# A change to a kernel

A Trainium2 kernel in raw Bass. Each change is traced through the code before it is run; then its result is given, and at the end why.

## The inputs

The reference program's inputs, by name, type and shape:

~~~text
L0_attn_a_x: float32 [1, 2048, 128]
L0_attn_a_W_K: float32 [16, 64, 128]
L0_attn_a_W_Q: float32 [16, 64, 128]
L0_attn_a_W_V: float32 [16, 64, 128]
L0_attn_a_W_O: float32 [128, 1024]
L0_attn_b_w_qkv: float32 [384, 128]
L0_attn_b_b_qkv: float32 [384]
L0_attn_b_w_out: float32 [128, 128]
L0_attn_b_b_out: float32 [128]
L0_ffn_w_red: float32 [128, 16]
L0_ffn_wg: float32 [8, 16]
L0_ffn_w1: float32 [8, 128, 512]
L0_ffn_b1: float32 [8, 512]
L0_ffn_w2: float32 [8, 512, 128]
L0_ffn_b2: float32 [8, 128]
~~~

## The kernel

This version passes the check below. Parts that the changes do not touch are left out, as marked.

~~~python
from contextlib import ExitStack
import concourse.bass as bass
from concourse import mybir
F32 = mybir.dt.float32
F32R = mybir.dt.float32r
BF16 = mybir.dt.bfloat16
I32 = mybir.dt.int32
U32 = mybir.dt.uint32
ALU = mybir.AluOpType
ACT = mybir.ActivationFunctionType
AX = mybir.AxisListType
P = 128
BANK = 512
# ... lines 14 to 17 left out
        self.T, self.D = x.shape[1], x.shape[2]
        self.H, self.DH = w_k.shape[0], w_k.shape[1]
        self.NT = self.T // P
        self.NC = self.T // BANK
        self.TPC = BANK // P
        self.PAIRS = self.H * self.DH // P
        self.HL = 16
        self.E, self.GD = w_g.shape
        self.FCH = w_1.shape[2] // P
        self.SLOTS = self.NT + self.E - 1
def make_identity(pool, tile, done, ready):
    pool.memset(tile, 0.0).then_inc(done, 1)
    pool.wait_ge(done, 1)
    pool.affine_select(out=tile, in_=tile, compare_op=ALU.not_equal, fill=1.0, base=0,
                       pattern=[[-1, P]], channel_multiplier=1).then_inc(ready, 1)
# ... lines 33 to 85 left out
        last = ("act", "exp", p, j) + score_steps(j)[-1]
# ... lines 87 to 121 left out
    for s, (_, after) in steps.items():
# ... lines 123 to 127 left out
    ended, running, banks, turns, last, now = set(), [], [], [None, None], None, 0.0
# ... lines 129 to 162 left out
def attention(nc, shp, keep, x_in, w_k, w_q, w_v, w_o, fetch):
    T, D, DH, NT, NC, TPC, PAIRS = shp.T, shp.D, shp.DH, shp.NT, shp.NC, shp.TPC, shp.PAIRS
    x, ident = keep["x"], keep["ident"]
# ... lines 166 to 181 left out
    with ExitStack() as ctx:
        def sb(name, shape, dt=F32):
            return ctx.enter_context(nc.sbuf_tensor("at_" + name, shape, dt))
        sems = []
        def sem(name):
            sems.append(nc.alloc_semaphore("at_" + name))
            return sems[-1]
        ps = [ctx.enter_context(nc.psum_tensor(f"at_ps{i}", [P, BANK], F32)) for i in range(8)]
# ... lines 190 to 193 left out
        mv = keep["mv"]
        rstd = sb("rstd", [P, NT])
# ... lines 196 to 200 left out
        xnT = early(T)
# ... lines 202 to 214 left out
        xn = prob[1][2][:, 0:NT * D].rearrange("p (t d) -> p t d", d=D)
# ... lines 216 to 218 left out
        gap, factor, part = sb("gap", [P, 2, 4, NC]), sb("factor", [P, 2, 4, NC]), sb("part", [P, 2, 4, NC])
# ... lines 220 to 223 left out
        s_xin, s_win = sem("s_xin"), [sem(f"s_win{i}") for i in range(4)]
        s_c0, s_c1, s_c2, s_const = sem("s_c0"), sem("s_c1"), sem("s_c2"), sem("s_const")
        s_stat, s_aggr, s_std, s_rstd, s_xn = (sem(n) for n in ("s_stat", "s_aggr", "s_std", "s_rstd", "s_xn"))
        s_setT, s_setcp = sem("s_setT"), sem("s_setcp")
        s_second = [sem(f"s_second{c}") for c in range(NC)]
        s_proj, s_hi, s_lo, s_vproj, s_v = sem("s_proj"), sem("s_hi"), sem("s_lo"), sem("s_vproj"), sem("s_v")
        s_score, s_max, s_exp = sem("s_score"), sem("s_max"), sem("s_exp")
        s_low, s_gap, s_factor, s_part, s_total, s_rinv = (sem(n) for n in ("s_low", "s_gap", "s_factor", "s_part", "s_total", "s_rinv"))
        s_scale, s_fix = sem("s_scale"), {e: sem("s_fix_" + e) for e in ("pool", "dve")}
        s_turn = [sem(f"s_turn{h}") for h in range(2)]
        s_probT = [sem(f"s_probT{h}") for h in range(2)]
        s_value, s_zT, s_o, s_add, s_add2 = sem("s_value"), sem("s_zT"), sem("s_o"), sem("s_add"), sem("s_add2")
        N_SET = 4 * PAIRS // TPC + NC
        with nc.Block() as block:
            @block.sync
            def _(sp):
# ... lines 240 to 251 left out
                sp.wait_ge(s_proj, 2 * NC * PAIRS)
                sp.wait_ge(s_vproj, NC * PAIRS)
# ... lines 254 to 258 left out
            def _(pool):
# ... lines 260 to 263 left out
                pool.affine_select(out=maskb[:, :], in_=maskb[:, :], compare_op=ALU.is_ge, fill=MASKED, base=0,
                                   pattern=[[-1, P]], channel_multiplier=1).then_inc(s_const, 1)
                for it in order["pool"]:
# ... lines 267 to 273 left out
                    elif kind == "weigh":
                        pool.wait_ge(s_factor, count_of["act", "factor", p, j])
                        pool.wait_ge(s_exp, count_of[("act", "exp", p, j) + score_steps(j)[-1]])
                        pool.tensor_tensor(part[:, k, :, 0:n], factor[:, k, :, 0:n], esum[:, k, :, 0:n], ALU.mult).then_inc(s_part, 1)
                    elif kind == "scale":
# ... lines 279 to 285 left out
                        else:
                            pool.tensor_tensor(scale[:, k, :, 0:n], factor[:, k, :, 0:n], share, ALU.mult).then_inc(s_scale, 1)
                    elif kind == "fix":
# ... lines 289 to 292 left out
                        pool.tensor_scalar(cols, cols, scale[:, k, u, c:c + 1], None, ALU.mult).then_inc(s_fix["pool"], 1)
            @block.vector
            def _(dve):
# ... lines 296 to 298 left out
                for t in range(NT):
                    dve.wait_ge(s_stat, t + 1)
                    dve.bn_aggr(mv[:, t, :], stats[:, t, :]).then_inc(s_aggr, 1)
                dve.wait_ge(s_std, 1)
                dve.reciprocal(rstd[:, :], rstd[:, :]).then_inc(s_rstd, 1)
                dve.wait_ge(s_rstd, 1)
                for t in range(NT):
                    dve.tensor_scalar(xn[:, t, :], x[:, t, :], mv[:, t, 0:1], rstd[:, t:t + 1],
                                      ALU.subtract, ALU.mult).then_inc(s_xn, 1)
                for it in order["dve"]:
                    kind, p = it[:2]
                    if kind == "max":
# ... lines 311 to 314 left out
                        score = ("score", p, j, i, h, c)
                        dve.wait_ge(s_score, count_of[("pe",) + score])
                        bank = ring[use_of[score] % RING][:, 0:width(j, i, c)]
                        dve.tensor_reduce(nmax[:, q % 2, 2 * i + h, c:c + 1], bank, AX.X, ALU.max, negate=True).then_inc(s_max, 1)
                    elif kind == "peak":
# ... lines 320 to 322 left out
                        dve.tensor_reduce(low[:, k, :], nmax[:, k, :, 0:n], AX.X, ALU.min).then_inc(s_low, 1)
                    elif kind == "total":
                        j = it[2]
                        n, k = chunks(j), place[p, j] % 2
                        if n == 1:
                            dve.wait_ge(s_exp, count_of[("act", "exp", p, j) + score_steps(j)[-1]])
                            dve.reciprocal(rinv[:, k, :].unsqueeze(2), esum[:, k, :, 0:1]).then_inc(s_rinv, 1)
                            continue
                        dve.wait_ge(s_part, count_of["pool", "weigh", p, j])
                        dve.tensor_reduce(total[:, k, :], part[:, k, :, 0:n], AX.X, ALU.add).then_inc(s_total, 1)
                        dve.wait_ge(s_total, count_of["pool", "weigh", p, j])
                        dve.reciprocal(rinv[:, k, :], total[:, k, :]).then_inc(s_rinv, 1)
# ... lines 335 to 341 left out
                    elif kind == "fix":
# ... lines 343 to 347 left out
                        dve.tensor_scalar(cols, cols, scale[:, k, u, c:c + 1], None, ALU.mult).then_inc(s_fix["dve"], 1)
                    elif kind == "add":
# ... lines 350 to 354 left out
                        rows = x[:, 2 * j:2 * j + 2, :]
                        o = ring[use_of["out", p, j] % RING][:, 0:2 * D]
                        dve.tensor_tensor(rows, o.rearrange("p (t d) -> p t d", d=D), rows, ALU.add).then_inc(s_add, 1)
# ... lines 358 to 379 left out
            def _(act):
                act.wait_ge(s_aggr, NT)
                act.activation(rstd[:, :], mv[:, :, 1], ACT.Sqrt, bias=keep["eps"][:, 0:1]).then_inc(s_std, 1)
# ... lines 383 to 385 left out
                for i in range(N_SET):
                    act.wait_ge(s_setT, i + 1)
                    act.activation(dst[i], ps[i % 8][:, :], ACT.Copy).then_inc(s_setcp, 1)
                act.activation(zT[0][:, 0:1], keep["eps"][:, 0:1], ACT.Exp)
                for it in order["act"]:
# ... lines 391 to 399 left out
                    elif kind == "factor":
# ... lines 401 to 403 left out
                        act.activation(factor[:, k, :, 0:n], gap[:, k, :, 0:n], ACT.Exp).then_inc(s_factor, 1)
# ... lines 405 to 436 left out
            def _(pe):
# ... lines 438 to 452 left out
                def free_bank(it):
# ... lines 454 to 462 left out
                    else:
                        pe.wait_ge(s_add, count_of[("dve", "add") + old[1:]])
                for it in order["pe"]:
# ... lines 466 to 493 left out
                    elif kind == "value":
# ... lines 495 to 500 left out
                        for g in run_of(j, end):
                            for h, b in ((0, 0), (1, 0), (1, 1), (0, 1)):
# ... lines 503 to 505 left out
                                part_of = slice(DH * h, DH * (h + 1))
# ... lines 507 to 510 left out
                    elif kind == "out":
# ... lines 512 to 519 left out
                    elif kind == "project":
                        _, _, c, i = it
                        free_bank(it)
                        pe.matmul(ring[use_of[it] % RING][:, :], wT["kq"[i]][:, p, :], xnT[:, c * BANK:(c + 1) * BANK],
                                  start=True, stop=True).then_inc(s_proj, 1)
                    elif kind == "vproject":
                        m = it[2]
                        free_bank(it)
                        for b in range(TPC):
                            t = m * TPC + b
                            last = pe.matmul(ring[use_of[it] % RING][:, b * P:(b + 1) * P], xnT[:, t * P:(t + 1) * P], wT["v"][:, p, :],
# ... lines 531 to 534 left out
def ffn(nc, shp, keep, tag, w_red, w_g, scratch_in, scratch_out, has_stats, out=None, beside=None):
    T, D, NT, NC, TPC = shp.T, shp.D, shp.NT, shp.NC, shp.TPC
    E, GD, FCH, SLOTS = shp.E, shp.GD, shp.FCH, shp.SLOTS
    x, ident, wall, gate = keep["x"], keep["ident"], keep["wall"], keep["gate"]
    W1, W2, B1, B2 = keep["wall_cols"]
    WCOLS = keep["wall"].shape[2]
    U, LOADED = 4, 8
    make_gate = has_stats
    with ExitStack() as ctx:
        def sb(name, shape, dt=F32):
            return ctx.enter_context(nc.sbuf_tensor(tag + name, shape, dt))
        sems = []
        def sem(name):
            sems.append(nc.alloc_semaphore(tag + name))
# ... lines 549 to 584 stand in the diff
        def ranks(c):
            return ps[6 + c % 2][:, 0:E * (TPC + 1)].rearrange("p (e t) -> p e t", t=TPC + 1)
        def in_turn(offsets, emit):
            for n in range(SLOTS + max(offsets.values())):
                for stage, off in offsets.items():
                    if 0 <= n - off < SLOTS:
                        emit(stage, n - off, (n - off) % U)
        def tiles_of(c):
            return range(TPC * c, TPC * (c + 1))
        with nc.Block() as block:
            @block.sync
            def _(sp):
                if make_gate:
                    sp.dma_start(wred[:, :], w_red).then_inc(s_gin, 16)
                    sp.dma_start(wg[:, :], w_g).then_inc(s_wg, 16)
                if beside:
                    beside["sync"](sp)
                sp.wait_ge(s_slot, 2)
                sp.wait_ge(s_scat, 16 * NT)
                for s in range(SLOTS):
                    k = s % LOADED
                    if s >= LOADED:
                        sp.wait_ge(s_ys, s - LOADED + 1)
                    row = sp.value_load(slot_row[0:1, s:s + 1], min_val=0, max_val=E * T + (E - 2) * P)
# ... lines 609 to 626 stand in the diff
                pool.wait_ge(keep["s_scratch"], keep["scratch_ready"])
# ... lines 628 to 634 stand in the diff
                    pool.indirect_dma_start(scratch_out[:, :], bass.IndirectOffsetOnAxis(ap=back[k][:, :], axis=0),
                                            ys[k][:, :], None).then_inc(s_store[k], 16)
            @block.vector
            def _(dve):
                links = [0]
                def link(ins):
                    links[0] += 1
                    ins.then_inc(s_chain, 1)
                    dve.wait_ge(s_chain, links[0])
                def gate_weights(c):
                    if c == 0:
                        dve.wait_ge(s_wg, 16)
                        link(dve.tensor_tensor(wg2[:, :], wg[:, :], wg[:, :], ALU.mult))
                        dve.tensor_reduce(wgs[:, :], wg2[:, :], AX.X, ALU.add).then_inc(s_wgsq, 1)
                    elif c == 1:
                        dve.wait_ge(s_wgr, 1)
                        link(dve.tensor_scalar(wgr[:, :], wgr[:, :], 1e-4, None, ALU.max))
                        link(dve.reciprocal(wgr[:, :], wgr[:, :]))
                        dve.tensor_scalar(wgn[:, :], wg[:, :], wgr[:, 0:1], None, ALU.mult).then_inc(s_wgn, 1)
                    elif c == 2:
                        dve.wait_ge(s_wgTp, 1)
                        dve.tensor_copy(wredT[:, :], gateT_ps[:, 0:D])
                        dve.tensor_copy(wgnT[:, :], gateT_ps[:, D:D + E]).then_inc(s_wgT, 1)
                    else:
                        dve.wait_ge(s_gateP, 1)
                        dve.tensor_copy(gate[:, :], gate_ps).then_inc(s_gate, 1)
                def statistics(c):
                    for t in tiles_of(c):
                        dve.bn_stats(stats[:, t, :], x[:, t, :]).then_inc(s_stat, 1)
                    for t in tiles_of(c):
                        dve.wait_ge(s_stat, t + 1)
                        dve.bn_aggr(mv[:, t, :], stats[:, t, :]).then_inc(s_aggr, 1)
                def norm(c):
                    rows = slice(TPC * c, TPC * (c + 1))
                    dve.wait_ge(s_std, c + 1)
# ... lines 670 to 676 stand in the diff
                    dve.wait_ge(s_lg, c + 1)
                    link(dve.tensor_reduce(lmax[:, rows], logits(c), AX.X, ALU.max))
                    dve.tensor_tensor(sub[:, rows, :], logits(c), lmax[:, rows].unsqueeze(2).to_broadcast([P, TPC, E]),
                                      ALU.subtract).then_inc(s_sub, 1)
                    dve.wait_ge(s_sub, c + 1)
                    link(dve.scalar_tensor_tensor(prio[:, rows, :], sub[:, rows, :], 0.0, keep["prio"][:, rows, :], ALU.is_ge, ALU.mult))
                    link(dve.tensor_reduce(best[:, rows], prio[:, rows, :], AX.X, ALU.max))
# ... lines 684 to 692 stand in the diff
                    statistics(0)
                    statistics(1)
                if make_gate:
                    for c in range(NC):
                        norm(c)
                        gate_weights(c)
                    choose(0)
                    for c in range(1, NC):
                        choose(c)
                        find_place(c - 1)
                else:
                    norm(0)
                    for c in range(1, NC):
                        norm(c)
                        if c + 1 < NC:
                            statistics(c + 1)
                        if c >= 2:
                            find_place(c - 2)
                        choose(c - 1)
                    find_place(NC - 2)
                    choose(NC - 1)
                find_place(NC - 1)
                count = ranks(NC - 1)[:, :, TPC:TPC + 1]
                link(dve.tensor_tensor(over[:, :, :], count.to_broadcast([P, E, NT]), keep["full"][:, :, :], ALU.is_gt))
                link(dve.tensor_reduce(tiles[:, :], over[:, :, :], AX.X, ALU.add))
                link(dve.tensor_tensor_scan(ends[:, :], keep["ones8"][:, :], tiles[:, :], 0.0, ALU.mult, ALU.add))
                dve.tensor_scalar(gain[:, :], tiles[:, :], -float(P), float(T), ALU.mult, ALU.add)
                link(dve.tensor_tensor(passed[:, :, :], keep["slots"][:, :, :], ends[0:1, :].unsqueeze(1).to_broadcast([1, SLOTS, E]), ALU.is_ge))
                link(dve.tensor_tensor(moved[:, :, :], passed[:, :, :], gain[0:1, :].unsqueeze(1).to_broadcast([1, SLOTS, E]), ALU.mult))
                link(dve.tensor_reduce(row_f[:, :], moved[:, :, :], AX.X, ALU.add))
# ... lines 723 to 736 stand in the diff
                        e = dve.value_load(slot_e[0:1, s:s + 1], min_val=0, max_val=E - 1)
                        dve.tensor_copy(wfix[k][:, :], wall[:, bass.ds(e, 1), :].rearrange("p a n -> p (a n)")).then_inc(s_w, 1)
                    elif stage == "xT":
                        dve.wait_ge(s_xsTp, s + 1)
# ... lines 741 to 758 stand in the diff
                    if not has_stats:
                        act.wait_ge(s_aggr, (c + 1) * TPC)
                    rows = slice(c * TPC, (c + 1) * TPC)
                    act.activation(rstd[:, rows], mv[:, rows, 1], ACT.Sqrt, bias=keep["eps"][:, 0:1]).then_inc(s_std, 1)
                    if make_gate and c == 1:
                        act.wait_ge(s_wgsq, 1)
                        act.activation(wgr[:, :], wgs[:, :], ACT.Sqrt).then_inc(s_wgr, 1)
                    if not make_gate and c:
                        act.wait_ge(s_xnTp, c)
                        act.activation(xnT[:, (c - 1) * BANK:c * BANK], ps[(c - 1) % 2][:, :], ACT.Copy).then_inc(s_xnT, 1)
                for c in range(0 if make_gate else NC - 1, NC):
                    act.wait_ge(s_xnTp, c + 1)
                    act.activation(xnT[:, c * BANK:(c + 1) * BANK], ps[c % 2][:, :], ACT.Copy).then_inc(s_xnT, 1)
                for c in range(NC):
                    act.wait_ge(s_sub, c + 1)
                    act.activation(ex[:, TPC * c:TPC * (c + 1), :], sub[:, TPC * c:TPC * (c + 1), :], ACT.Exp).then_inc(s_ex, 1)
                if beside:
                    beside["scalar"](act, ps[4])
                def emit(stage, s, k):
                    act.wait_ge(s_w, s + 1)
                    act.wait_ge(s_h, s + 1)
                    if s >= U:
                        act.wait_ge(s_y, s - U + 1)
                    for f in range(FCH):
                        last = act.activation(hT[k][:, f, :], ps[2 + s % 2][:, f * P:(f + 1) * P], ACT.Gelu,
                                              bias=wfix[k][:, B1.start + f:B1.start + f + 1])
                    last.then_inc(s_gelu, 1)
                in_turn({"gelu": 2}, emit)
            @block.tensor
            def _(pe):
                def turn(c):
                    if c >= 2:
# ... lines 791 to 797 stand in the diff
                    if c >= 2:
                        pe.wait_ge(s_sub, c - 1)
                    for t in tiles_of(c):
                        last = pe.matmul(logits(c)[:, t % TPC, :], xnT[:, t * P:(t + 1) * P], gate[:, :], start=True, stop=True)
                    last.then_inc(s_lg, 1)
                def rank(c):
                    pe.wait_ge(s_hot, c + 1)
                    if c >= 2:
                        pe.wait_ge(s_pos, c - 1)
                    pe.matmul(ranks(c), keep["all"][0:1, :], keep["region"][:, :, :], start=True, stop=False)
                    for d in range(c):
                        for t in range(TPC):
                            pe.matmul(ranks(c), keep["all"][:, :], onehot[:, d, :, t:t + 1].to_broadcast([P, E, TPC + 1]), start=False, stop=False)
                    for t in range(TPC):
                        pe.matmul(ranks(c)[:, :, t:t + 1], keep["before"][:, :], onehot[:, c, :, t:t + 1], start=False, stop=False)
                        last = pe.matmul(ranks(c)[:, :, t + 1:TPC + 1], keep["all"][:, :], onehot[:, c, :, t:t + 1].to_broadcast([P, E, TPC - t]),
# ... lines 814 to 816 left out
                if make_gate:
                    pe.wait_ge(s_gin, 16)
                    pe.transpose(gateT_ps[:, 0:D], wred[:, :], ident[:, :])
                    pe.wait_ge(s_wgn, 1)
                    pe.transpose(gateT_ps[:, D:D + E], wgn[:, :], ident[0:E, 0:E]).then_inc(s_wgTp, 1)
# ... lines 822 to 827 left out
                    for c in range(NC):
# ... lines 829 to 831 left out
                else:
                    for c in range(1, NC):
# ... lines 834 to 836 left out
                    score_experts(NC - 1)
                rank(NC - 1)
                if beside:
                    pe.wait_ge(beside["tensor"](pe, ps[4]), 1)
                def emit(stage, s, k):
                    if stage == "xT":
                        pe.wait_ge(s_xs[s % LOADED], 16 * (s // LOADED + 1))
                        if s >= 2:
                            pe.wait_ge(s_xsT, s - 1)
                        pe.transpose(ps[s % 2][:, 0:P], xs[s % LOADED][:, 0:D], ident[:, :]).then_inc(s_xsTp, 1)
                    elif stage == "h":
                        pe.wait_ge(s_xsT, s + 1)
                        pe.wait_ge(s_w, s + 1)
# ... lines 850 to 855 left out
                    else:
                        pe.wait_ge(s_gelu, s + 1)
                        if s >= 2:
                            pe.wait_ge(s_ys, s - 1)
# ... lines 860 to 866 left out
def linear_setup(nc, ctx, shp, keep, w_qkv, b_qkv, w_out, b_out):
    D, DL = shp.D, shp.D // shp.HL
    ident = keep["ident"]
    def sb(name, shape, dt=F32):
        return ctx.enter_context(nc.sbuf_tensor("li_" + name, shape, dt))
    def sem(name):
        return ctx.enter_context(nc.semaphore("li_" + name))
# ... lines 874 to 878 left out
    s_in, s_bias, s_bo, s_c, s_const = sem("s_in"), sem("s_bias"), sem("s_bo"), sem("s_c"), sem("s_const")
    s_sum, s_shift, s_fold, s_wTp, s_wT = sem("s_sum"), sem("s_shift"), sem("s_fold"), sem("s_wTp"), sem("s_wT")
    def on_sync(sp):
# ... lines 882 to 884 left out
        sp.dma_start(b_out_all[:, :], b_out.unsqueeze(0).to_broadcast([P, D])).then_inc(s_bo, 16)
    def on_gpsimd(pool):
# ... lines 887 to 889 left out
        pool.affine_select(out=upto[:, :], in_=upto[:, :], compare_op=ALU.is_ge, fill=0.0, base=0,
                           pattern=[[1, P]], channel_multiplier=-1).then_inc(s_const, 1)
        pool.affine_select(out=block_mask[:, :, :], in_=block_mask[:, :, :], compare_op=ALU.is_ge, fill=0.0, base=0,
                           pattern=[[-DL, shp.HL], [0, DL + 1]], channel_multiplier=1).then_inc(s_c, 1)
        pool.wait_ge(s_c, 3)
        pool.affine_select(out=block_mask[:, :, :], in_=block_mask[:, :, :], compare_op=ALU.is_ge, fill=0.0, base=DL - 1,
                           pattern=[[DL, shp.HL], [0, DL + 1]], channel_multiplier=-1).then_inc(s_const, 1)
    def on_vector(dve):
        dve.wait_ge(s_in, 32)
        dve.tensor_reduce(w_sum[:, :], w_nat[:, 0:3, :], AX.X, ALU.add).then_inc(s_sum, 1)
        dve.wait_ge(s_sum, 1)
# ... lines 901 to 903 left out
        dve.scalar_tensor_tensor(w_nat[:, 0:3, :], b_col[:, :].unsqueeze(2).to_broadcast([P, 3, D]), 1.0 / D, w_nat[:, 0:3, :],
                                 ALU.mult, ALU.add).then_inc(s_fold, 1)
# ... lines 906 to 916 left out
def linear_attention(nc, shp, keep):
    D, NT = shp.D, shp.NT
    HL, DL = shp.HL, D // shp.HL
    VX = HL * (DL + 1)
    OUTER = D * (DL + 1)
    U = 2
    x, ident = keep["x"], keep["ident"]
    li = keep["li"]
    wT, b_out_all, upto, block_mask = (li[n] for n in ("wT", "b_out_all", "upto", "block_mask"))
    TPC, NC, EPS = shp.TPC, shp.NC, 1e-6
    with ExitStack() as ctx:
        def sb(name, shape, dt=F32):
            return ctx.enter_context(nc.sbuf_tensor("li_" + name, shape, dt))
# ... lines 930 to 932 left out
        def sem(name):
            sems.append(nc.alloc_semaphore("li_" + name))
            return sems[-1]
        def psum(name, cols):
            return ctx.enter_context(nc.psum_tensor("li_" + name, [P, cols], F32))
# ... lines 938 to 941 left out
        stats, mv, rstd = sb("stats", [P, NT, 6]), sb("mv", [P, NT, 2]), sb("rstd", [P, NT])
        table = sb("table", [P, 2])
        xn, xT = pair("xn", [P, D]), pair("xT", [D, P])
        neg, ex = pair("neg", [P, 2 * D]), pair("ex", [P, 2 * D])
        qk, v1 = pair("qk", [P, 2 * D]), pair("v1", [P, HL, DL + 1])
        outer, prod = pair("outer", [P, HL, DL + 1, DL]), sb("prod", [P, HL, DL + 1, DL])
        qT, mine, state = pair("qT", [D, P]), pair("mine", [P, VX]), pair("state", [P, VX])
        own, tot = sb("own", [P, HL, DL + 1]), sb("tot", [P, HL, DL + 1])
        den, o, oT = sb("den", [P, HL]), pair("o", [P, HL, DL]), pair("oT", [P, P])
        s_one, s_xb, s_den = sem("s_one"), sem("s_xb"), sem("s_den")
        s_stat, s_aggr, s_std, s_rstd = sem("s_stat"), sem("s_aggr"), sem("s_std"), sem("s_rstd")
        s_xn, s_xTp, s_xT, s_z, s_neg, s_ex, s_v, s_qk = (sem(n) for n in ("s_xn", "s_xTp", "s_xT", "s_z", "s_neg", "s_ex", "s_v", "s_qk"))
        s_outer, s_sums, s_prod, s_past, s_mine, s_state, s_inter = (
            sem(n) for n in ("s_outer", "s_sums", "s_prod", "s_past", "s_mine", "s_state", "s_inter"))
        s_qTp, s_qT, s_own, s_tot, s_rden, s_o, s_oTp, s_oT, s_out, s_x = (
            sem(n) for n in ("s_qTp", "s_qT", "s_own", "s_tot", "s_rden", "s_o", "s_oTp", "s_oT", "s_out", "s_x"))
        def rows_of(c):
            return slice(0, TPC) if c == 0 else slice(TPC, NT)
        def in_turn(offsets, emit):
            for n in range(NT + max(offsets.values())):
                for stage, off in offsets.items():
                    if 0 <= n - off < NT:
                        emit(stage, n - off, (n - off) % U)
        with nc.Block() as block:
            @block.gpsimd
            def _(pool):
# ... lines 968 to 970 left out
                def emit(stage, t, k):
                    if stage == "norm":
# ... lines 973 to 975 left out
                        pool.tensor_scalar(xn[k][:, :], x[:, t, :], mv[:, t, 0:1], rstd[:, t:t + 1],
                                           ALU.subtract, ALU.mult).then_inc(s_xn, 1)
                    elif stage == "bias":
                        pool.wait_ge(s_xn, t + 1)
                        pool.tensor_tensor(x[:, t, :], x[:, t, :], b_out_all[:, :], ALU.add).then_inc(s_xb, 1)
                    elif stage == "state":
# ... lines 982 to 984 left out
                        pool.tensor_tensor(state[k][:, :], mine[k][:, :], block_mask[:, :, :].rearrange("p h e -> p (h e)"),
                                           ALU.mult).then_inc(s_state, 1)
                    else:
# ... lines 988 to 995 left out
                        pool.tensor_tensor(outer[k][:, :, :, :], kk, vv, ALU.mult).then_inc(s_outer, 1)
                in_turn({"norm": 0, "outer": 2, "state": 3, "bias": 4}, emit)
            @block.vector
            def _(dve):
                for c in range(2):
# ... lines 1001 to 1003 left out
                    for t in tiles:
                        dve.wait_ge(s_stat, t + 1)
                        dve.bn_aggr(mv[:, t, :], stats[:, t, :]).then_inc(s_aggr, 1)
                    dve.wait_ge(s_std, c + 1)
                    dve.reciprocal(rstd[:, rows_of(c)], rstd[:, rows_of(c)]).then_inc(s_rstd, 1)
                def emit(stage, t, k):
                    if stage == "y":
                        dve.wait_ge(s_out, t + 1)
                        dve.wait_ge(s_xb, t + 1)
                        dve.tensor_tensor(x[:, t, :], out, x[:, t, :], ALU.add).then_inc(s_x, 1)
                    elif stage == "sums":
                        dve.wait_ge(s_sums, t + 1)
                        qq = qk[k][:, 0:D].rearrange("p (h d) -> p h d", d=DL).unsqueeze(2).to_broadcast([P, HL, DL + 1, DL])
                        dve.tensor_tensor(prod[:, :, :, :], sums_ps[:, 0:OUTER].rearrange("p (h e d) -> p h e d", e=DL + 1, d=DL),
                                          qq, ALU.mult).then_inc(s_prod, 1)
                    elif stage == "features":
                        dve.wait_ge(s_ex, t + 1)
# ... lines 1021 to 1023 left out
                        dve.scalar_tensor_tensor(qk[k][:, :], z_ps[:, 0:2 * D], 0.0, ex[k][:, :], ALU.max, ALU.add).then_inc(s_qk, 1)
                    else:
                        dve.wait_ge(s_prod, t + 1)
                        dve.tensor_reduce(own[:, :, :], prod[:, :, :, :], AX.X, ALU.add).then_inc(s_own, 1)
                        dve.wait_ge(s_own, t + 1)
                        if t:
                            dve.wait_ge(s_inter, t)
                            dve.tensor_tensor(tot[:, :, :], inter.rearrange("p (h e) -> p h e", e=DL + 1), own[:, :, :], ALU.add).then_inc(s_tot, 1)
# ... lines 1032 to 1034 left out
                        dve.tensor_scalar(den[:, :].unsqueeze(2), tot[:, :, DL:DL + 1], EPS, None, ALU.add).then_inc(s_den, 1)
                        dve.wait_ge(s_den, t + 1)
                        dve.reciprocal(den[:, :], den[:, :]).then_inc(s_rden, 1)
# ... lines 1038 to 1040 left out
                        dve.tensor_tensor(o[k][:, :, :], tot[:, :, 0:DL], den[:, :].unsqueeze(2).to_broadcast([P, HL, DL]), ALU.mult).then_inc(s_o, 1)
                in_turn({"heads": 3, "features": 1, "y": 5, "sums": 2}, emit)
            @block.scalar
            def _(act):
                act.activation(table[:, 0:1], keep["eps"][:, 0:1], ACT.Sqrt)
                def deviation(c):
                    act.wait_ge(s_aggr, rows_of(c).stop)
                    act.activation(rstd[:, rows_of(c)], mv[:, rows_of(c), 1], ACT.Sqrt, bias=keep["eps"][:, 0:1]).then_inc(s_std, 1)
                deviation(0)
                def emit(stage, t, k):
# ... lines 1051 to 1055 left out
                    elif stage == "past":
# ... lines 1057 to 1059 left out
                        act.activation(mine[k][:, :], past, ACT.Copy).then_inc(s_mine, 1)
                    elif stage == "xT":
# ... lines 1062 to 1064 left out
                        act.activation(xT[k][:, :], xT_ps, ACT.Identity, bias=keep["ones8"][:, 0:1]).then_inc(s_xT, 1)
# ... lines 1066 to 1068 left out
                    elif stage == "z":
# ... lines 1070 to 1079 left out
                        act.activation(ex[k][:, :], neg[k][:, :], ACT.Exp, scale=-1.0).then_inc(s_ex, 1)
                    else:
                        act.wait_ge(s_oTp, t + 1)
                        if t >= U:
                            act.wait_ge(s_out, t - U + 1)
# ... lines 1085 to 1087 left out
            def _(pe):
# ... lines 1089 to 1106 left out
                def emit(stage, t, k):
                    if stage == "y":
# ... lines 1109 to 1111 left out
                        pe.matmul(out, oT[k][:, :], wT[:, 3, :], start=True, stop=True).then_inc(s_out, 1)
                    elif stage == "qT":
                        pe.wait_ge(s_qk, t + 1)
                        turn_bank_free(t, "q")
                        pe.transpose(qT_ps, qk[k][:, 0:D], ident[:, :]).then_inc(s_qTp, 1)
# ... lines 1117 to 1139 left out
                    elif stage == "xT":
                        pe.wait_ge(s_xn, t + 1)
                        turn_bank_free(t, "x")
                        pe.transpose(xT_ps, xn[k][:, :], ident[:, :]).then_inc(s_xTp, 1)
                    elif stage == "z":
# ... lines 1145 to 1148 left out
                        pe.matmul(z_ps[:, 0:3 * D], xT[k][:, :], wT[:, 0:3, :].rearrange("p a f -> p (a f)"), start=True, stop=True).then_inc(s_z, 1)
                    else:
                        pe.wait_ge(s_o, t + 1)
                        turn_bank_free(t, "o")
                        pe.transpose(oT_ps, o[k][:, :, :].rearrange("p h e -> p (h e)"), ident[:, :]).then_inc(s_oTp, 1)
                in_turn({"qT": 2, "z": 1, "y": 5, "xT": 0, "sums": 2, "oT": 4}, emit)
        nc.clear_and_free_semaphores(sems)
        nc.all_engine_barrier()
def prepare(nc, shp, keep, f_w1, f_b1, f_w2, f_b2, scratch_ins):
    E, FCH, D, NT, SLOTS, TPC = shp.E, shp.FCH, shp.D, shp.NT, shp.SLOTS, shp.TPC
    W1, W2, B1, B2 = keep["wall_cols"]
    wall = keep["wall"]
    s_z, s_c = keep["s_z"], keep["s_c"]
    PIECES = shp.PAIRS - 2
    with nc.Block() as block:
        @block.vector
        def _(dve):
            dve.memset(keep["eps"][:, :], LN_EPS)
            dve.memset(keep["zeros"][:, :], 0.0).then_inc(s_z, 1)
# ... lines 1168 to 1172 left out
        def _(pool):
            pool.iota(keep["region_f"][:, :, :], pattern=[[shp.T, E], [0, TPC + 1]], base=0, channel_multiplier=0,
                      allow_small_or_imprecise_dtypes=True).then_inc(s_c, 1)
            pool.iota(keep["full"][:, :, :], pattern=[[0, E], [P, NT]], base=0, channel_multiplier=0,
                      allow_small_or_imprecise_dtypes=True)
            pool.iota(keep["prio"][:, :, :], pattern=[[0, NT], [-1, E]], base=E, channel_multiplier=0,
                      allow_small_or_imprecise_dtypes=True)
            pool.iota(keep["slots"][:, :, :], pattern=[[1, SLOTS], [0, E]], base=0, channel_multiplier=0,
                      allow_small_or_imprecise_dtypes=True)
            pool.iota(keep["unused"][:, :], pattern=[[P, SLOTS]], base=0, channel_multiplier=1)
            pool.wait_ge(s_c, 1)
            pool.memset(keep["region_f"][:, :, TPC:TPC + 1], 0.0).then_inc(s_c, 1)
            pool.memset(keep["before"][:, :], 1.0).then_inc(s_c, 1)
            pool.wait_ge(s_c, 3)
            pool.affine_select(out=keep["before"][:, :], in_=keep["before"][:, :], compare_op=ALU.is_gt, fill=0.0, base=0,
                               pattern=[[1, P]], channel_multiplier=-1)
    def fetch(sp, p):
        if 1 <= p <= PIECES:
            sp.wait_ge(s_z, 1)
            for scratch in scratch_ins:
# ... lines 1193 to 1199 stand in the diff
            sp.dma_start(wall[:, :, W2.start + f * D:W2.start + (f + 1) * D],
                         f_w2[:, f * P:(f + 1) * P, :].rearrange("e p d -> p e d")).then_inc(keep["s_wall"], 16)
            sp.dma_start(wall[:, :, B1.start + f:B1.start + f + 1],
                         f_b1[:, f * P:(f + 1) * P].rearrange("e (p a) -> p e a", a=1), allow_slow_non_contiguous=True).then_inc(keep["s_wall"], 16)
        sp.dma_start(wall[:, :, B2], f_b2.unsqueeze(0).to_broadcast([P, E, D])).then_inc(keep["s_wall"], 16)
    keep["load_wall"] = load_wall
    keep["scratch_ready"] = 16 * 2 * PIECES
    return fetch
def bass_hybrid_layers(nc, a_x, w_k, w_q, w_v, w_o, b_wqkv, b_bqkv, b_wout, b_bout,
                       f_wred, f_wg, f_w1, f_b1, f_w2, f_b2, out):
# ... lines 1210 to 1222 stand in the diff
            "region": sb("region", [1, E, shp.TPC + 1], BF16), "region_f": sb("region_f", [1, E, shp.TPC + 1]), "full": sb("full", [P, E, NT]), "prio": sb("prio", [P, NT, E]),
# ... lines 1224 to 1229 stand in the diff
            keep[n] = ctx.enter_context(nc.semaphore(n))
        fetch = prepare(nc, shp, keep, f_w1, f_b1, f_w2, f_b2, scratch_in)
        attention(nc, shp, keep, a_x, w_k, w_q, w_v, w_o, fetch)
        beside = linear_setup(nc, ctx, shp, keep, b_wqkv, b_bqkv, b_wout, b_bout)
        ffn(nc, shp, keep, "f0_", f_wred, f_wg, scratch_in[0], scratch_out[0], True, beside=beside)
        linear_attention(nc, shp, keep)
        ffn(nc, shp, keep, "f1_", f_wred, f_wg, scratch_in[1], scratch_out[1], False, out[0])
_INS = ['L0_attn_a_x', 'L0_attn_a_W_K', 'L0_attn_a_W_Q', 'L0_attn_a_W_V', 'L0_attn_a_W_O',
        'L0_attn_b_w_qkv', 'L0_attn_b_b_qkv', 'L0_attn_b_w_out', 'L0_attn_b_b_out',
        'L0_ffn_w_red', 'L0_ffn_wg', 'L0_ffn_w1', 'L0_ffn_b1', 'L0_ffn_w2', 'L0_ffn_b2']
_OUTS = [((1, 2048, 128), 'float32')]
def kernel(**inputs):
    import numpy as _np
# ... lines 1243 to 1247 left out
    for name in _INS:
        a = _np.ascontiguousarray(inputs[name])
        arrays[f"in_{name}_dram"] = a
        args.append(nc.dram_tensor(f"in_{name}_dram", a.shape, _mybir.dt.from_np(a.dtype), kind="ExternalInput").ap())
    for i, (shape, dtype) in enumerate(_OUTS):
        dt = _mybir.dt.from_np(_np.dtype(dtype))
        args.append(nc.dram_tensor(f"out_{i}_dram", shape, dt, kind="ExternalOutput").ap())
    bass_hybrid_layers(nc, *args)
    r = _run(nc, [arrays], core_ids=[0])
    got = tuple(r.results[0][f"out_{i}_dram"] for i in range(len(_OUTS)))
    return got[0]
~~~

## The check

Each version is built for the chip and then run in the instruction-level simulator with its race detector on. The run must end, and the outputs must be finite and agree with the reference within bounds. A version can fail by a data race, a semaphore race, a deadlock, NaN or inf, wrong values, a read of memory that it has not written, or a refusal by the build. The simulator fills memory that was never written with NaN and refuses most reads of bytes that still belong to an earlier tile.

## Change 1, to the kernel above

~~~diff
--- before.py
+++ after.py
@@ -549,36 +549,36 @@
             return sems[-1]
         ps = [ctx.enter_context(nc.psum_tensor(f"{tag}ps{i}", [P, BANK], F32)) for i in range(8)]
         stats, rstd, mv = sb("stats", [P, NT, 6]), sb("rstd", [P, NT]), keep["mv"]
-        xn, xnT = sb("xn", [P, NT, D + 1]), sb("xnT", [D, T])
+        tok, xnT = keep["rows"], sb("xnT", [D, T])
+        xn, scores = tok[:, :, 0:D], tok[:, :, D + 1]
         wred, wg = sb("wred", [D, GD]), sb("wg", [E, GD])
         wg2, wgs, wgr, wgn, wgnT = sb("wg2", [E, GD]), sb("wgs", [E, 1]), sb("wgr", [E, 1]), sb("wgn", [E, GD]), sb("wgnT", [GD, E])
         wredT = sb("wredT", [GD, D])
         lmax, sub, ex = sb("lmax", [P, NT]), sb("sub", [P, NT, E]), sb("ex", [P, NT, E])
         prio, best = sb("prio", [P, NT, E]), sb("best", [P, NT])
         onehot = sb("onehot", [P, NC, E, TPC], BF16)
-        den, score = sb("den", [P, NT]), sb("score", [P, NT])
+        den = sb("den", [P, NT])
         over, tiles, ends, gain = sb("over", [P, E, NT]), sb("tiles", [P, E]), sb("ends", [P, E]), sb("gain", [P, E])
         place, pos, pos_u = sb("place", [P, NC, E, TPC]), sb("pos", [P, NT]), sb("pos_u", [P, NT], U32)
         passed, moved = sb("passed", [1, SLOTS, E]), sb("moved", [1, SLOTS, E])
         slot_f, slot_e = sb("slot_f", [1, SLOTS]), sb("slot_e", [1, SLOTS], I32)
         row_f, slot_row = sb("row_f", [1, SLOTS]), sb("slot_row", [1, SLOTS], I32)
-        xs = [sb(f"xs{k}", [P, D + 1]) for k in range(LOADED)]
+        xs = [sb(f"xs{k}", [P, 2 * D + 2]) for k in range(LOADED)]
         xsT = [sb(f"xsT{k}", [D, P]) for k in range(U)]
         wfix = [sb(f"wfix{k}", [P, WCOLS]) for k in range(U)]
         hT = [sb(f"hT{k}", [P, FCH, P]) for k in range(U)]
         ys = [sb(f"ys{k}", [P, D]) for k in range(U)]
         back = [sb(f"back{k}", [P, 1], U32) for k in range(U)]
-        got = sb("got", [P, NT, D])
+        xb = [sb(f"xb{k}", [P, D]) for k in range(U)]
         s_stat, s_aggr, s_std, s_rstd = sem("s_stat"), sem("s_aggr"), sem("s_std"), sem("s_rstd")
         s_gin, s_xn, s_xnTp, s_xnT = sem("s_gin"), sem("s_xn"), sem("s_xnTp"), sem("s_xnT")
         s_wg, s_wgsq, s_wgn, s_wgTp, s_wgT = sem("s_wg"), sem("s_wgsq"), sem("s_wgn"), sem("s_wgTp"), sem("s_wgT")
         s_gateP, s_gate, s_lg, s_sub, s_ex = sem("s_gateP"), sem("s_gate"), sem("s_lg"), sem("s_sub"), sem("s_ex")
         s_hot, s_rank, s_chain, s_pos, s_slot = sem("s_hot"), sem("s_rank"), sem("s_chain"), sem("s_pos"), sem("s_slot")
-        s_ids, s_scat, s_wgr, s_sum, s_out = sem("s_ids"), sem("s_scat"), sem("s_wgr"), sem("s_sum"), sem("s_out")
+        s_ids, s_scat, s_wgr, s_mix, s_out = sem("s_ids"), sem("s_scat"), sem("s_wgr"), sem("s_mix"), sem("s_out")
         s_xs = [sem(f"s_xs{k}") for k in range(LOADED)]
         s_xsTp, s_xsT, s_w, s_h, s_gelu, s_y, s_ys = (sem(n) for n in ("s_xsTp", "s_xsT", "s_w", "s_h", "s_gelu", "s_y", "s_ys"))
         s_store = [sem(f"s_store{k}") for k in range(U)]
-        s_got = [sem(f"s_got{c}") for c in range(NC)]
         gateT_ps, gate_ps = ps[4][0:GD, 0:D + E], ps[5][:, 0:E]
         def logits(c):
             return ps[2 + c % 2][:, 0:TPC * E].rearrange("p (t e) -> p t e", e=E)
@@ -609,18 +609,17 @@
                     sp.dma_start(xs[k][:, :], scratch_in[bass.ds(row, P), :]).then_inc(s_xs[k], 16)
                 for k in range(U):
                     sp.wait_ge(s_store[k], 16 * len(range(k, SLOTS, U)))
-                rows = scratch_out[SLOTS * P:SLOTS * P + T, :].rearrange("(c t p) d -> c p t d", p=P, t=TPC)
+                rows = scratch_out[SLOTS * P:SLOTS * P + T, :]
                 for c in range(NC):
-                    sp.dma_start(got[:, TPC * c:TPC * (c + 1), :], rows[c]).then_inc(s_got[c], 16)
-                if out is not None:
-                    rows = out.rearrange("(c t p) d -> c p t d", p=P, t=TPC)
-                    for c in range(NC):
-                        sp.wait_ge(s_sum, c + 1)
-                        sp.dma_start(rows[c], x[:, TPC * c:TPC * (c + 1), :]).then_inc(s_out, 16)
-                    sp.wait_ge(s_out, 16 * NC)
+                    part = rows[c * BANK:(c + 1) * BANK, :]
+                    if out is None:
+                        sp.dma_start(x[:, TPC * c:TPC * (c + 1), :], part.rearrange("(t p) d -> p t d", p=P)).then_inc(s_out, 16)
+                    else:
+                        sp.dma_start(out[c * BANK:(c + 1) * BANK, :], part).then_inc(s_out, 16)
+                sp.wait_ge(s_out, 16 * NC)
             @block.gpsimd
             def _(pool):
-                pool.iota(xn[:, :, D:D + 1].bitcast(U32), pattern=[[P, NT], [0, 1]], base=SLOTS * P, channel_multiplier=1).then_inc(s_ids, 1)
+                pool.iota(tok[:, :, D:D + 1].bitcast(U32), pattern=[[P, NT], [0, 1]], base=SLOTS * P, channel_multiplier=1).then_inc(s_ids, 1)
                 if beside:
                     beside["gpsimd"](pool)
                 pool.wait_ge(s_ids, 1)
@@ -628,7 +627,7 @@
                 for t in range(NT):
                     pool.wait_ge(s_pos, t // TPC + 1)
                     pool.indirect_dma_start(scratch_in[:, :], bass.IndirectOffsetOnAxis(ap=pos_u[:, t:t + 1], axis=0),
-                                            xn[:, t, :], None).then_inc(s_scat, 16)
+                                            tok[:, t, :], None).then_inc(s_scat, 16)
                 for s in range(SLOTS):
                     k = s % U
                     pool.wait_ge(s_ys, s + 1)
@@ -670,7 +669,7 @@
                     dve.reciprocal(rstd[:, rows], rstd[:, rows]).then_inc(s_rstd, 1)
                     dve.wait_ge(s_rstd, c + 1)
                     for t in tiles_of(c):
-                        dve.tensor_scalar(xn[:, t, 0:D], x[:, t, :], mv[:, t, 0:1], rstd[:, t:t + 1],
+                        dve.tensor_scalar(xn[:, t, :], x[:, t, :], mv[:, t, 0:1], rstd[:, t:t + 1],
                                           ALU.subtract, ALU.mult).then_inc(s_xn, 1)
                 def choose(c):
                     rows = slice(TPC * c, TPC * (c + 1))
@@ -684,9 +683,12 @@
                     dve.tensor_tensor(onehot[:, c, :, :].rearrange("p e t -> p t e"), prio[:, rows, :],
                                       best[:, rows].unsqueeze(2).to_broadcast([P, TPC, E]), ALU.is_equal).then_inc(s_hot, 1)
                 def find_place(c):
+                    rows = slice(TPC * c, TPC * (c + 1))
+                    dve.wait_ge(s_ex, c + 1)
+                    link(dve.tensor_reduce(den[:, rows], ex[:, rows, :], AX.X, ALU.add))
+                    dve.reciprocal(scores[:, rows], den[:, rows])
                     dve.wait_ge(s_rank, c + 1)
                     link(dve.tensor_tensor(place[:, c, :, :], ranks(c)[:, :, 0:TPC], onehot[:, c, :, :], ALU.mult))
-                    rows = slice(TPC * c, TPC * (c + 1))
                     link(dve.tensor_reduce(pos[:, rows], place[:, c, :, :].rearrange("p e t -> p t e"), AX.X, ALU.add))
                     dve.tensor_copy(pos_u[:, rows], pos[:, rows]).then_inc(s_pos, 1)
                 if not has_stats:
@@ -723,14 +725,12 @@
                 dve.scalar_tensor_tensor(slot_row[:, :], keep["slots"][:, :, 0], float(P), row_f[:, :], ALU.mult, ALU.add).then_inc(s_slot, 1)
                 link(dve.tensor_reduce(slot_f[:, :], passed[:, :, :], AX.X, ALU.add))
                 dve.tensor_scalar(slot_e[:, :], slot_f[:, :], float(E - 1), None, ALU.min).then_inc(s_slot, 1)
-                dve.wait_ge(s_ex, NC)
-                link(dve.tensor_reduce(den[:, :], ex[:, :, :], AX.X, ALU.add))
-                dve.reciprocal(score[:, :], den[:, :])
                 if beside:
                     beside["vector"](dve)
                 dve.wait_ge(keep["s_wall"], 16 * (2 * FCH + 2))
                 dve.wait_ge(s_slot, 2)
                 def emit(stage, s, k):
+                    mine = xs[s % LOADED]
                     if stage == "weights":
                         if s >= U:
                             dve.wait_ge(s_ys, s - U + 1)
@@ -741,18 +741,22 @@
                         if s >= U:
                             dve.wait_ge(s_h, s - U + 1)
                         dve.tensor_copy(xsT[k][:, :], ps[s % 2][:, 0:P]).then_inc(s_xsT, 1)
+                    elif stage == "mix":
+                        dve.wait_ge(s_w, s + 1)
+                        dve.wait_ge(s_xs[s % LOADED], 16 * (s // LOADED + 1))
+                        if s >= U:
+                            dve.wait_ge(s_ys, s - U + 1)
+                        dve.scalar_tensor_tensor(xb[k][:, :], wfix[k][:, B2], mine[:, D + 1:D + 2], mine[:, D + 2:2 * D + 2],
+                                                 ALU.mult, ALU.add).then_inc(s_mix, 1)
                     else:
                         dve.wait_ge(s_y, s + 1)
                         if s >= U:
                             dve.wait_ge(s_store[k], 16 * (s // U))
-                        dve.tensor_tensor(back[k][:, :], xs[s % LOADED][:, D:D + 1].bitcast(U32), keep["unused"][:, s:s + 1], ALU.max)
-                        dve.tensor_tensor(ys[k][:, :], ps[4 + s % 2][:, 0:D], wfix[k][:, B2], ALU.add).then_inc(s_ys, 1)
-                in_turn({"xT": 1, "weights": 0, "y": 3}, emit)
-                for c in range(NC):
-                    dve.wait_ge(s_got[c], 16)
-                    for t in tiles_of(c):
-                        last = dve.scalar_tensor_tensor(x[:, t, :], got[:, t, :], score[:, t:t + 1], x[:, t, :], ALU.mult, ALU.add)
-                    last.then_inc(s_sum, 1)
+                        dve.tensor_tensor(back[k][:, :], mine[:, D:D + 1].bitcast(U32), keep["unused"][:, s:s + 1], ALU.max)
+                        dve.wait_ge(s_mix, s + 1)
+                        dve.scalar_tensor_tensor(ys[k][:, :], ps[4 + s % 2][:, 0:D], mine[:, D + 1:D + 2], xb[k][:, :],
+                                                 ALU.mult, ALU.add).then_inc(s_ys, 1)
+                in_turn({"xT": 1, "weights": 0, "y": 3, "mix": 2}, emit)
             @block.scalar
             def _(act):
                 for c in range(NC):
@@ -791,7 +795,7 @@
                         pe.wait_ge(s_xnT, c - 1)
                     for t in tiles_of(c):
                         pe.wait_ge(s_xn, t + 1)
-                        last = pe.transpose(ps[c % 2][:, t % TPC * P:(t % TPC + 1) * P], xn[:, t, 0:D], ident[:, :])
+                        last = pe.transpose(ps[c % 2][:, t % TPC * P:(t % TPC + 1) * P], xn[:, t, :], ident[:, :])
                     last.then_inc(s_xnTp, 1)
                 def score_experts(c):
                     pe.wait_ge(s_xnT, c + 1)
@@ -1193,7 +1197,7 @@
                 rows = scratch.rearrange("(s p) d -> p s d", p=P)
                 n = rows.shape[1]
                 a, b = n * (p - 1) // PIECES, n * p // PIECES
-                sp.dma_start(rows[:, a:b, :], keep["zeros"][:, :].unsqueeze(1).to_broadcast([P, b - a, D + 1])).then_inc(keep["s_scratch"], 16)
+                sp.dma_start(rows[:, a:b, 0:D + 1], keep["zeros"][:, :].unsqueeze(1).to_broadcast([P, b - a, D + 1])).then_inc(keep["s_scratch"], 16)
     def load_wall(sp):
         sp.dma_start(wall[:, :, W1], f_w1.rearrange("e d f -> d e f")).then_inc(keep["s_wall"], 16)
         for f in range(FCH):
@@ -1210,13 +1214,13 @@
     shp = Shapes(a_x, w_k, f_wg, f_w1)
     NT, D, E = shp.NT, shp.D, shp.E
     hid = shp.FCH * P
-    scratch_in = [nc.dram_tensor(f"slots_in{i}", (shp.E * shp.T + (shp.E - 1) * P, D + 1), F32).ap() for i in range(2)]
+    scratch_in = [nc.dram_tensor(f"slots_in{i}", (shp.E * shp.T + (shp.E - 1) * P, 2 * D + 2), F32).ap() for i in range(2)]
     scratch_out = [nc.dram_tensor(f"slots_out{i}", (shp.T + shp.SLOTS * P, D), F32).ap() for i in range(2)]
     with ExitStack() as ctx:
         def sb(name, shape, dt=F32):
             return ctx.enter_context(nc.sbuf_tensor(name, shape, dt))
         keep = {
-            "x": sb("x", [P, NT, D]), "ident": sb("ident", [P, P]), "eps": sb("eps", [P, 1]), "zeros": sb("zeros", [P, D + 1]), "gate": sb("gate", [D, E]),
+            "rows": sb("rows", [P, NT, 2 * D + 2]), "ident": sb("ident", [P, P]), "eps": sb("eps", [P, 1]), "zeros": sb("zeros", [P, D + 1]), "gate": sb("gate", [D, E]),
             "late": sb("late", [P, shp.T + 3 * shp.PAIRS * P + 2 * (2 * NT - 5) * P]),
             "wall_cols": (slice(0, hid), slice(hid, 2 * hid), slice(2 * hid, 2 * hid + shp.FCH),
                           slice(2 * hid + shp.FCH, 2 * hid + shp.FCH + D)),
@@ -1224,6 +1228,7 @@
             "slots": sb("slots", [1, shp.SLOTS, E]), "unused": sb("unused", [P, shp.SLOTS], U32), "mv": sb("mv", [P, NT, 2]), "ones8": sb("ones8", [P, E]),
             "before": sb("before", [P, P], BF16), "all": sb("all", [P, P], BF16),
         }
+        keep["x"] = keep["rows"][:, :, D + 2:2 * D + 2]
         row = 2 * hid + shp.FCH + D
         keep["wall"] = keep["late"][:, 0:E * row].rearrange("p (e n) -> p e n", n=row)
         for n in ("s_z", "s_c", "s_scratch", "s_wall"):
~~~

### Trace

1. Hunks in order.
   - ffn buffers: `xn` becomes a view of `keep["rows"]`, with `scores` its column D+1. `xs` widens to 2D+2, `got` and `score` go, `xb` comes; `s_sum`/`s_got` become `s_mix`.
   - sync: the final DMAs go from `scratch_out` straight into `x` or `out`, counted on `s_out`.
   - gpsimd: the iota and the scatter use `tok`.
   - vector: `xn` indexing changes; `find_place` gains `dve.wait_ge(s_ex, c + 1)`, a reduce and a reciprocal, and the tail loses them. A stage "mix" is added, "y" changes, and the last loop goes.
   - tensor: the transpose reads the `xn` view.
   - prepare: the zero fill covers only columns 0:D+1.
   - top: `scratch_in` has 2D+2 columns; `rows` replaces `x`, which becomes a view.

2. Shapes. D=128, T=2048, P=128, BANK=512, so NT=16, NC=4, TPC=4. With `E` experts, SLOTS=16+E-1. A row of `tok` has 258 fp32 words: 0:128 xn, 128 id, 129 score, 130:258 x. `keep["x"]` is columns 130:258, 128 wide, as its users expect. The dim-0 step remains one tensor row, so the view keeps to the Trainium skill's SBUF rule that partitions come from dim 0 alone.

3. Space. Per partition, keep gains 16*130*4=8320 bytes. Each ffn loses 8256 (`xn`), 8192 (`got`) and 64 (`score`) and gains 4128 (`xs`) and 2048 (`xb`). The attention total rests on left-out allocations, so it cannot be formed.

4. Does the scatter read a complete `tok` row? xn comes from `norm`, the id from the iota waited on through `s_ids`, x from attention or the linear layer in earlier blocks. The score comes from `dve.reciprocal(scores[:, rows], den[:, rows])`. The pool waits `s_pos >= t // TPC + 1`, raised by the `pos_u` copy, which follows the reciprocal on the vector queue with two linked operations between them. Each link waits for completion, and the queue is strict FIFO by the Trainium skill's TensorE page. This closes.

5. Mix and y order. `in_turn` emits at trip n: xT(n-1), weights(n), y(n-3), mix(n-2). First trips: n=0 weights(0); n=1 xT(0), weights(1); n=2 xT(1), weights(2), mix(0); n=3 xT(2), weights(3), y(0), mix(1). y(0) waits `s_mix >= 1`, supplied at n=2. A middle trip, n=10: mix(8) waits `s_ys >= 5`, from y(4) at n=7, and `s_xs[0] >= 32`, whose load waits `s_ys >= 1`. The last mix and y follow the same offsets. `wfix[k]` is rewritten only after `s_ys >= s - 3`, after y(s-4), which already waited for mix(s-4). This stage has no cycle.

6. Who writes the padding rows of `scratch_in`? The fill writes only `rows[:, a:b, 0:D + 1]`; the scatter writes T=2048 whole rows. The slots load SLOTS*128 rows, more than 2048, so padding rows load columns 129:258 that nothing wrote. Their ids are 0, so `back` takes `unused` and their results land in rows below SLOTS*P of `scratch_out`, which the final DMA never reads. Mix is row-wise and the transpose reads only 0:D, which is zeroed, so no live row is contaminated. Still, these are NaN operands on the way in f0. Whether a copied, discarded DRAM word stops the run is not shown by the code. The suspicion stays open.

7. Final DMAs. The sync queue waits for all `s_store[k]`, so every store has landed before `part` is read. For `out is None`, the DMA writes `x`, whose readers in this pass are norm and the scatter; `s_scat >= 16*NT` was waited on before, and the block then ends after `s_out >= 64`. No conflict appears.

8. The moved wait on `s_ex` in f0 (`make_gate` true). DVE does norm(0..3) first, then choose(0), choose(1), find_place(0). ACT does five Sqrts (one of them for the gate weights, gated by `s_wgsq`), four copies gated by `s_xnTp`, then Exp(0) gated by `s_sub >= 1`, which choose(0) supplies. All norms precede find_place, so Exp(0) can run as far as the printed lines show.

9. The same wait in f1 (`make_gate` false). DVE order: statistics(0), statistics(1), norm(0); c=1: norm(1), statistics(2), choose(0); c=2: norm(2), statistics(3), then `if c >= 2: find_place(c - 2)`, which is find_place(0). It now starts with `dve.wait_ge(s_ex, 1)`. norm(3) comes only at c=3, behind that wait.

10. Can ACT raise `s_ex` to 1 at that point? Its only increment is in the Exp loop, after `for c in range(0 if make_gate else NC - 1, NC)`. For f1 that loop is c=3: `act.wait_ge(s_xnTp, c + 1)`, a wait for 4. `s_xnTp` rises once per `turn(c)`, and turn(3) does `pe.wait_ge(s_xn, t + 1)` for t=12..15, up to 16. After norm(2), `s_xn` is 12. The increments 13 to 16 come from norm(3), behind find_place(0). ACT's Sqrt for c=3 passes before that, since statistics(3) is done, but then its xnT copy needs the fourth transpose.

11. The cycle: DVE waits `s_ex >= 1`; ACT waits `s_xnTp >= 4`; PE's turn(3) needs `s_xn >= 13`; DVE holds norm(3). Every link is printed, and ACT and DVE queues are strict FIFO, so no schedule avoids it. Before the change, find_place(0) waited only for `s_rank`, and `s_ex` was waited on after the whole loop.

12. Weighing. The cycle in f1 is certain on every schedule. The unwritten padding columns in f0 are met earlier in time, but their values are confined to discarded rows, and whether the check stops on them rests on unseen behaviour. The forecast is a hang in the second feed-forward pass, with the padding NaN as the alternative.

Verdict before the run: it deadlocks (chance of passing: 3 in 100).

### Result

The version produced NaN or inf.

~~~text
NonfiniteError: slots_in0 has 12513 nan elements, 37.890625%
~~~

## Trying a fix

Step 6: one `slots_in0` load has 128*258 = 33024 words; 12513 = 97*129 are columns 129:258 of 97 padding rows, outside `0:D + 1`. The fill must cover both halves. Steps 9 to 11 add f1's cycle, which an earlier Exp(0) opens.

~~~diff
--- before.py
+++ after.py
@@ -771,10 +771,14 @@
                         act.wait_ge(s_xnTp, c)
                         act.activation(xnT[:, (c - 1) * BANK:c * BANK], ps[(c - 1) % 2][:, :], ACT.Copy).then_inc(s_xnT, 1)
+                def exponential(c):
+                    act.wait_ge(s_sub, c + 1)
+                    act.activation(ex[:, TPC * c:TPC * (c + 1), :], sub[:, TPC * c:TPC * (c + 1), :], ACT.Exp).then_inc(s_ex, 1)
+                if not make_gate:
+                    exponential(0)
                 for c in range(0 if make_gate else NC - 1, NC):
                     act.wait_ge(s_xnTp, c + 1)
                     act.activation(xnT[:, c * BANK:(c + 1) * BANK], ps[c % 2][:, :], ACT.Copy).then_inc(s_xnT, 1)
-                for c in range(NC):
-                    act.wait_ge(s_sub, c + 1)
-                    act.activation(ex[:, TPC * c:TPC * (c + 1), :], sub[:, TPC * c:TPC * (c + 1), :], ACT.Exp).then_inc(s_ex, 1)
+                for c in range(0 if make_gate else 1, NC):
+                    exponential(c)
                 if beside:
                     beside["scalar"](act, ps[4])
@@ -1198,5 +1202,7 @@
                 n = rows.shape[1]
                 a, b = n * (p - 1) // PIECES, n * p // PIECES
-                sp.dma_start(rows[:, a:b, 0:D + 1], keep["zeros"][:, :].unsqueeze(1).to_broadcast([P, b - a, D + 1])).then_inc(keep["s_scratch"], 16)
+                for half in range(2):
+                    sp.dma_start(rows[:, a:b, half * (D + 1):(half + 1) * (D + 1)],
+                                 keep["zeros"][:, :].unsqueeze(1).to_broadcast([P, b - a, D + 1])).then_inc(keep["s_scratch"], 16)
     def load_wall(sp):
         sp.dma_start(wall[:, :, W1], f_w1.rearrange("e d f -> d e f")).then_inc(keep["s_wall"], 16)
@@ -1208,5 +1214,5 @@
         sp.dma_start(wall[:, :, B2], f_b2.unsqueeze(0).to_broadcast([P, E, D])).then_inc(keep["s_wall"], 16)
     keep["load_wall"] = load_wall
-    keep["scratch_ready"] = 16 * 2 * PIECES
+    keep["scratch_ready"] = 16 * 2 * 2 * PIECES
     return fetch
 def bass_hybrid_layers(nc, a_x, w_k, w_q, w_v, w_o, b_wqkv, b_bqkv, b_wout, b_bout,
~~~

Two fills of 129 columns zero all 258, and `scratch_ready` counts both, with no SBUF added. In f1, Exp(0) needs only choose(0) and lets find_place(0) end; norm(3) then releases the fourth transpose before Exp(1), and choose(1) and choose(2) precede the later exponentials. The count of `s_ex` stays four. The tensor queue's left-out loop and code in the later passes that the stop hid are the remaining risks, judged modest. Chance of passing: 85 in 100.

The patched version passed the check.

The run confirms that the padding rows now have a writer and that f1 ends. It tests neither hunk alone, so the cycle is not proven by a run, and the version was not run on a chip. By the code the wider fill changes no result that is kept; the check needs it, while the earlier Exp(0) is the hunk that a chip would need too. The patch cures the fault and gives up no part of the change; it issues twice as many fill DMAs. "Exp(0) needs only choose(0)" is false: in ACT's queue it also stands behind `act.wait_ge(s_xnTp, c)` for c = 3.

## Why change 1 failed

The rule is the check's own: the simulator fills unwritten memory with NaN, and a version fails by NaN or by "a read of memory that it has not written". Discarding the result afterwards does not lift it. Before the change the fill covered the whole D+1 row, so every padding row was written.

That the stop came at `sp.dma_start(xs[k][:, :], scratch_in[bass.ds(row, P), :])` is likely, as the message names only the tensor.

By the code a chip would not be harmed by the unwritten columns: `back` becomes `unused`, and the results are never read back.

The trace in hindsight. Step 6 found the exact rows and columns and then left them open: "Whether a copied, discarded DRAM word stops the run is not shown by the code." The check's text does show it. Step 12 then ranked the f1 cycle first, though the padding load is equally certain, since SLOTS*128 exceeds 2048 whenever E is above 1, and it lies in f0, before f1 starts.

The waits of the cycle in steps 9 to 11 are printed, but no run showed it, and "Every link is printed" in step 11 says too much: the lines of the tensor queue that call `turn` in f1 are left out. The patched version does not have it: `exponential(0)` stands before the last xnT copy, so `s_ex` can reach 1 while norm(3) is still pending.

To carry over. When a DRAM scratch row is widened, check that every new column of every row the loads read, padding included, is written before the load, by the initial fill or by another writer; under this check a discarded row still counts.
